# A change to a kernel

A Trainium2 kernel in Tile for eight cores. Each change is traced through the code before it is run; then its result is given, and at the end why.

## The inputs

From the reference program:

~~~python
kernel_name = 'mk_prb_d1_jaxref_r4_488456'
_drawn_inputs = setup_float32
def setup_float32(seed: int=0):
    np.random.seed(seed)
    _w = jnp.asarray
    def _L0_attn_setup():
        import jax, jax.numpy as jnp
        import numpy as np
        B, L, D = (4, 1024, 256)
        LN_EPS = 1e-05
        SCAN_EPS = 1e-08
        key = jax.random.key(0)
        ks = jax.random.split(key, 5)
        s = 1.0 / np.sqrt(D)
        return {'X': jax.random.normal(ks[0], (B, L, D), dtype=jnp.float32), 'Wa': jax.random.normal(ks[1], (D, D), dtype=jnp.float32) * s, 'ba': jnp.zeros((D,), dtype=jnp.float32), 'Wb': jax.random.normal(ks[2], (D, D), dtype=jnp.float32) * s, 'bb': jnp.zeros((D,), dtype=jnp.float32), 'Wc': jax.random.normal(ks[3], (D, D), dtype=jnp.float32) * s, 'bc': jnp.zeros((D,), dtype=jnp.float32), 'gamma': jnp.ones((D,), dtype=jnp.float32), 'beta': jnp.zeros((D,), dtype=jnp.float32), 'h0': jax.random.normal(ks[4], (1, D), dtype=jnp.float32)}
    _L0_attn_in = _L0_attn_setup()
    def _L0_ffn_setup():
        import jax, jax.numpy as jnp
        import numpy as np
        EMB = 256
        FF = 4 * EMB
        def _ternary(w):
            scale = jnp.maximum(jnp.mean(jnp.abs(w)), 1e-08)
            w_t = jnp.clip(jnp.round(w / scale), -1.0, 1.0)
            return w + jax.lax.stop_gradient(w_t - w)
        key = jax.random.key(0)
        kx, k1, k2, kb1, kb2 = jax.random.split(key, 5)
        x = jax.random.normal(kx, (4, 512, EMB), dtype=jnp.float32)
        lim1 = 1.0 / np.sqrt(EMB)
        lim2 = 1.0 / np.sqrt(FF)
        W1 = jax.random.uniform(k1, (FF, EMB), jnp.float32, -lim1, lim1)
        b1 = jax.random.uniform(kb1, (FF,), jnp.float32, -lim1, lim1)
        W2 = jax.random.uniform(k2, (EMB, FF), jnp.float32, -lim2, lim2)
        b2 = jax.random.uniform(kb2, (EMB,), jnp.float32, -lim2, lim2)
        return {'x': x, 'W1': W1, 'b1': b1, 'W2': W2, 'b2': b2}
    _L0_ffn_in = _L0_ffn_setup()
    _d = {'L0_attn_X': _L0_attn_in['X'], 'L0_attn_Wa': _L0_attn_in['Wa'], 'L0_attn_ba': _L0_attn_in['ba'], 'L0_attn_Wb': _L0_attn_in['Wb'], 'L0_attn_bb': _L0_attn_in['bb'], 'L0_attn_Wc': _L0_attn_in['Wc'], 'L0_attn_bc': _L0_attn_in['bc'], 'L0_attn_gamma': _L0_attn_in['gamma'], 'L0_attn_beta': _L0_attn_in['beta'], 'L0_attn_h0': _L0_attn_in['h0'], 'L0_ffn_W1': _L0_ffn_in['W1'], 'L0_ffn_b1': _L0_ffn_in['b1'], 'L0_ffn_W2': _L0_ffn_in['W2'], 'L0_ffn_b2': _L0_ffn_in['b2']}
    _x0 = _d['L0_attn_X']
    _d['L0_attn_X'] = jax.random.normal(jax.random.fold_in(jax.random.key(0), 1), (4, 1024, 256), dtype=_x0.dtype)
    del _x0
    return _d
def setup_float32(seed=0):
    import zlib
    import numpy as np
    out = dict(_drawn_inputs(seed))
    spreads = {'L0_attn_ba': (0.0, 0.8),
     'L0_attn_bb': (0.0, 2.0),
     'L0_attn_bc': (0.0, 2.0),
     'L0_attn_gamma': (1.0, 0.6),
     'L0_attn_beta': (0.0, 0.8)}
    factors = {'L0_attn_Wa': 8.0,
     'L0_attn_Wb': 8.0,
     'L0_attn_Wc': 8.0,
     'L0_attn_h0': 39.373,
     'L0_ffn_b1': 24.272,
     'L0_ffn_b2': 64.0}
    for name, (base, spread) in spreads.items():
        noise = np.random.default_rng([zlib.crc32(name.encode()), seed]).standard_normal(out[name].shape)
        drawn = base * np.exp(spread * noise) if base else spread * noise
        out[name] = jnp.asarray(drawn.astype(out[name].dtype))
    for name, factor in factors.items():
        out[name] = (out[name] * factor).astype(out[name].dtype)
    return out
def setup_inputs():
    return {k: jnp.asarray(v).astype(jnp.bfloat16) for k, v in setup_float32(0).items()}
~~~

## The kernel

This version passes the check below.

~~~python
import math
import concourse.tile as tile
from concourse import masks, mybir
from concourse.replica_groups import get_cc_xor_peer_info
EPS = 1e-5
SCAN_EPS = 1e-8
NEG_LN_SCAN_EPS = -math.log(SCAN_EPS)
def input_shard_spec():
    return {"L0_attn_X": (("core_a", "core_b"), "hbm", None)}
def kernel(tc, ins, outs):
    nc = tc.nc
    dt = mybir.dt
    bf, f32, u16, i16 = dt.bfloat16, dt.float32, dt.uint16, dt.int16
    A = mybir.AluOpType
    AF = mybir.ActivationFunctionType
    ET = mybir.EngineType
    x_in = ins["L0_attn_X"]
    out = outs[0]
    with (
        tc.sbuf_pool(name="sb", bufs=1) as sb,
        tc.psum_pool(name="ps", bufs=1) as ps,
    ):
        x = sb.tile([128, 4, 256], bf, name="x")
        xr = x_in[0].rearrange("(j p) d -> p j d", p=128)
        nc.sync.dma_start(out=x[:, 0:2, :], in_=xr[:, 0:2, :])
        nc.scalar.dma_start(out=x[:, 2:4, :], in_=xr[:, 2:4, :])
        vraw = sb.tile([20, 128], bf, name="vraw")
        def vec(eng, name, row, n):
            src = ins[name]
            src = src[0] if len(src.shape) == 2 else src
            eng.dma_start(out=vraw[row : row + n, :], in_=src.rearrange("(r c) -> r c", c=128))
        wn = {}
        def load_w(eng, key, nm):
            wn[key] = sb.tile([128, 2, 256], bf, name="wn_" + key)
            eng.dma_start(out=wn[key][:], in_=ins[nm].rearrange("(t p) d -> p t d", p=128))
        load_w(nc.sync, "a", "L0_attn_Wa")
        vec(nc.scalar, "L0_attn_gamma", 6, 2)
        vec(nc.scalar, "L0_attn_beta", 8, 2)
        vec(nc.sync, "L0_attn_ba", 0, 2)
        vec(nc.gpsimd, "L0_attn_bb", 2, 2)
        vec(nc.gpsimd, "L0_attn_bc", 4, 2)
        vec(nc.gpsimd, "L0_attn_h0", 10, 2)
        vec(nc.gpsimd, "L0_ffn_b1", 12, 8)
        w1 = sb.tile([128, 8, 256], bf, name="w1")
        nc.scalar.dma_start(out=w1[:], in_=ins["L0_ffn_W1"].rearrange("(t p) d -> p t d", p=128))
        load_w(nc.sync, "b", "L0_attn_Wb")
        w2 = sb.tile([128, 2, 1024], bf, name="w2")
        nc.sync.dma_start(out=w2[:], in_=ins["L0_ffn_W2"].rearrange("(t p) f -> p t f", p=128))
        load_w(nc.sync, "c", "L0_attn_Wc")
        b2r = sb.tile([1, 256], bf, name="b2r")
        nc.sync.dma_start(out=b2r[:], in_=ins["L0_ffn_b2"].rearrange("(o d) -> o d", o=1))
        ident = sb.tile([128, 128], bf, name="ident")
        masks.make_identity(nc, ident[:])
        ones = sb.tile([128, 128], f32, name="ones")
        nc.vector.memset(ones[:], 1.0)
        onesb = sb.tile([128, 128], bf, name="onesb")
        nc.vector.memset(onesb[:], 1.0)
        zeros = sb.tile([128, 512], f32, name="zeros")
        nc.gpsimd.memset(zeros[:], 0.0)
        mhalf = sb.tile([128, 1], f32, name="mhalf")
        nc.vector.memset(mhalf[:], -0.5)
        every = sb.tile([128, 2, 4, 4, 256], bf, name="every")
        cin = sb.tile([128, 2], f32, name="cin")
        hin = sb.tile([128, 2], f32, name="hin")
        fo = sb.tile([128, 4, 256], bf, name="fo")
        st = sb.tile([128, 4, 6], f32, name="st")
        mv = sb.tile([128, 4, 2], f32, name="mv")
        vz = sb.tile([128, 4], f32, name="vz")
        vx = sb.tile([128, 4], f32, name="vx")
        rz = sb.tile([128, 4], f32, name="rz")
        rx = sb.tile([128, 4], f32, name="rx")
        z = sb.tile([128, 4, 256], bf, name="z")
        xn = sb.tile([128, 4, 256], bf, name="xn")
        r = sb.tile([128, 4, 256], f32, name="r")
        for g in range(2):
            for j in (2 * g, 2 * g + 1):
                nc.vector.bn_stats(out=st[:, j, :], in_=x[:, j, :])
                nc.vector.bn_aggr(out=mv[:, j, :], in_=st[:, j : j + 1, :])
            sl = slice(2 * g, 2 * g + 2)
            nc.vector.tensor_scalar(out=vz[:, sl], in0=mv[:, sl, 1], scalar1=1.0 + EPS, scalar2=EPS * EPS, op0=A.mult, op1=A.add)
            nc.gpsimd.tensor_tensor(out=rz[:, sl], in0=vz[:, sl], in1=mhalf[:].broadcast_to([128, 2]), op=A.pow)
        for j in range(4):
            nc.vector.tensor_scalar(out=z[:, j, :], in0=x[:, j, :], scalar1=mv[:, j, 0:1], scalar2=rz[:, j : j + 1], op0=A.subtract, op1=A.mult)
        nc.vector.tensor_scalar(out=vx[:], in0=mv[:, :, 1], scalar1=EPS, scalar2=None, op0=A.add)
        nc.gpsimd.tensor_tensor(out=rx[:], in0=vx[:], in1=mhalf[:].broadcast_to([128, 4]), op=A.pow)
        wT = {}
        def turn_w(key, copy):
            t = ps.tile([128, 2, 256], bf, tag="T", bufs=2, name="t_w" + key)
            for k in range(2):
                for e in range(2):
                    nc.tensor.transpose(t[:, k, e * 128 : (e + 1) * 128], wn[key][:, e, k * 128 : (k + 1) * 128], ident[:])
            wT[key] = sb.tile([128, 2, 256], bf, name="wT_" + key)
            copy(wT[key][:], t[:])
        turn_w("a", nc.scalar.copy)
        tv = ps.tile([128, 20], bf, tag="T", bufs=2, name="tv")
        nc.tensor.transpose(tv[:], vraw[:], ident[0:20, 0:20])
        vT = sb.tile([128, 20], f32, name="vT")
        nc.vector.tensor_copy(vT[:], tv[:])
        ba, bb, bc, gam, bet, h0, b1 = (vT[:, a:b] for a, b in ((0, 2), (2, 4), (4, 6), (6, 8), (8, 10), (10, 12), (12, 20)))
        nba = sb.tile([128, 2], f32, name="nba")
        nc.vector.tensor_scalar(out=nba[:], in0=ba, scalar1=-1.0, scalar2=None, op0=A.mult)
        zT = sb.tile([128, 2, 512], bf, name="zT")
        tz = ps.tile([128, 2, 512], bf, tag="T", bufs=2, name="tz")
        for j in range(4):
            for k in range(2):
                nc.tensor.transpose(tz[:, k, j * 128 : (j + 1) * 128], z[:, j, k * 128 : (k + 1) * 128], ident[:])
        for k in range(2):
            nc.vector.tensor_scalar(out=zT[:, k, :], in0=tz[:, k, :], scalar1=gam[:, k : k + 1], scalar2=bet[:, k : k + 1], op0=A.mult, op1=A.add)
        def project(key, tag):
            res = []
            for e in range(2):
                t = ps.tile([128, 512], f32, tag=tag, bufs=2, name=f"p_{key}{e}")
                for k in range(2):
                    nc.tensor.matmul(t[:], lhsT=wT[key][:, k, e * 128 : (e + 1) * 128], rhs=zT[:, k, :], start=k == 0, stop=k == 1)
                res.append(t)
            return res
        pa = project("a", "A")
        cs, msg = [], sb.tile([128, 2], f32, name="msg")
        for e in range(2):
            sp = sb.tile([128, 512], f32, name=f"sp{e}")
            nc.scalar.activation(sp[:], pa[e][:], AF.Softplus, bias=nba[:, e : e + 1], scale=-1.0)
            c = sb.tile([128, 512], f32, name=f"cs{e}")
            nc.vector.tensor_tensor_scan(c[:], sp[:], zeros[:], 0.0, A.add, A.add)
            nc.vector.tensor_scalar(out=msg[:, e : e + 1], in0=c[:, 511:512], scalar1=-1.0, scalar2=NEG_LN_SCAN_EPS, op0=A.mult, op1=A.add)
            cs.append(c)
        turn_w("b", nc.scalar.copy)
        pb = project("b", "B")
        hend = sb.tile([128, 2], f32, name="hend")
        with tc.collective(replica_groups=[list(range(8))], shared_outs=[every[:], cin[:], hin[:]], sems=6) as cc:
            s_c, s_h = cc.sems[0], cc.sems[1]
            s_out = cc.sems[2:6]
            cc.wait_entry_barrier(synchronizes=[every[:], cin[:], hin[:]])
            def to(arm, xor):
                pi = get_cc_xor_peer_info(arm.logical, xor)
                return dict(pid=pi.peer_pid, routing_id=pi.peer_routing_id, dma_engine_mask=pi.peer_dma_mask)
            def engines_from(arm, xor):
                return bin(get_cc_xor_peer_info(arm.logical ^ xor, xor).peer_dma_mask).count("1")
            for arm in tc.SwitchCoreId([ET.Pool], n=128):
                if arm.logical % 2 == 0:
                    nc.gpsimd.memset(cin[:], NEG_LN_SCAN_EPS)
                    nc.gpsimd.tensor_copy(hin[:], h0)
                    cc.remote_dma(cin[:], msg[:], remote_sem=s_c, **to(arm, 1))
                else:
                    cc.wait_inc(s_c, engines_from(arm, 1), acquire=[cin[:]])
                    cc.wait_inc(s_h, engines_from(arm, 1), acquire=[hin[:]])
            a_sb, w_sb = [], []
            for e in range(2):
                t = sb.tile([128, 512], f32, name=f"a{e}")
                nc.scalar.activation(t[:], pa[e][:], AF.Sigmoid, bias=ba[:, e : e + 1])
                a_sb.append(t)
            for e in range(2):
                t = sb.tile([128, 512], f32, name=f"w{e}")
                nc.scalar.activation(t[:], cs[e][:], AF.Sigmoid, bias=cin[:, e : e + 1], scale=-1.0)
                w_sb.append(t)
            h_sb = []
            for e in range(2):
                u = sb.tile([128, 512], f32, name=f"u{e}")
                nc.vector.scalar_tensor_tensor(out=u[:], in0=pb[e][:], scalar=bb[:, e : e + 1], in1=w_sb[e][:], op0=A.add, op1=A.mult)
                t = sb.tile([128, 512], f32, name=f"h{e}")
                nc.vector.tensor_tensor_scan(t[:], a_sb[e][:], u[:], hin[:, e : e + 1], A.mult, A.add)
                nc.vector.tensor_copy(hend[:, e : e + 1], t[:, 511:512])
                h_sb.append(t)
            for arm in tc.SwitchCoreId([ET.Pool], n=128):
                if arm.logical % 2 == 0:
                    cc.remote_dma(hin[:], hend[:], remote_sem=s_h, **to(arm, 1))
            turn_w("c", nc.vector.tensor_copy)
            pc = project("c", "C")
            y_sb = []
            for e in range(2):
                t = sb.tile([128, 512], bf, name=f"y{e}")
                nc.vector.scalar_tensor_tensor(out=t[:], in0=pc[e][:], scalar=bc[:, e : e + 1], in1=h_sb[e][:], op0=A.add, op1=A.mult)
                y_sb.append(t)
            for j in range(4):
                nc.gpsimd.tensor_scalar(out=xn[:, j, :], in0=x[:, j, :], scalar1=mv[:, j, 0:1], scalar2=rx[:, j : j + 1], op0=A.subtract, op1=A.mult)
            xT = sb.tile([128, 2, 512], bf, name="xT")
            tx = ps.tile([128, 2, 512], bf, tag="T", bufs=2, name="tx")
            for j in range(4):
                for k in range(2):
                    nc.tensor.transpose(tx[:, k, j * 128 : (j + 1) * 128], xn[:, j, k * 128 : (k + 1) * 128], ident[:])
            nc.scalar.copy(xT[:], tx[:])
            inv = {}
            for key, w in (("1", w1), ("2", w2)):
                aw = sb.tile([128, 2048], bf, name="aw" + key)
                flat = w[:].rearrange("p a b -> p (a b)")
                nc.vector.tensor_scalar(out=aw[:].bitcast(u16), in0=flat.bitcast(u16), scalar1=0x7FFF, scalar2=None, op0=A.bitwise_and)
                sp_ = ps.tile([128, 2], f32, tag="T", bufs=2, name="sum" + key)
                for q in range(16):
                    nc.tensor.matmul(sp_[:, 0:1], lhsT=aw[:, q * 128 : (q + 1) * 128], rhs=onesb[:, 0:1], start=q == 0, stop=q == 15)
                part = sb.tile([128, 1], f32, name="part" + key)
                nc.vector.tensor_copy(part[:], sp_[:, 0:1])
                nc.tensor.matmul(sp_[:, 1:2], lhsT=ones[:], rhs=part[:], start=True, stop=True)
                sc = sb.tile([128, 1], f32, name="sc" + key)
                nc.vector.tensor_scalar(out=sc[:], in0=sp_[:, 1:2], scalar1=1.0 / 262144.0, scalar2=1e-8, op0=A.mult, op1=A.max)
                inv[key] = sb.tile([128, 1], f32, name="inv" + key)
                nc.vector.reciprocal(inv[key][:], sc[:])
            def ternary(dst, src, key, nm):
                q = sb.tile([128, 1024], i16, tag="q", bufs=2, name=nm)
                nc.vector.tensor_scalar(out=q[:], in0=src, scalar1=inv[key][:], scalar2=1.0, op0=A.mult, op1=A.min)
                nc.vector.tensor_scalar(out=dst, in0=q[:], scalar1=-1.0, scalar2=None, op0=A.max)
            w1T = sb.tile([128, 2, 1024], bf, name="w1T")
            for k in range(2):
                t = ps.tile([128, 1024], bf, tag="T", bufs=2, name=f"t_w1{k}")
                for f in range(8):
                    nc.tensor.transpose(t[:, f * 128 : (f + 1) * 128], w1[:, f, k * 128 : (k + 1) * 128], ident[:])
                ternary(w1T[:, k, :], t[:], "1", f"q1{k}")
            hT = sb.tile([128, 8, 512], bf, name="hT")
            for f in range(8):
                ph = ps.tile([128, 512], f32, tag="A", bufs=2, name=f"ph{f}")
                for k in range(2):
                    nc.tensor.matmul(ph[:], lhsT=w1T[:, k, f * 128 : (f + 1) * 128], rhs=xT[:, k, :], start=k == 0, stop=k == 1)
                nc.scalar.activation(hT[:, f, :], ph[:], AF.Gelu, bias=b1[:, f : f + 1])
            w2T = sb.tile([128, 8, 256], bf, name="w2T")
            for q in range(2):
                t = ps.tile([128, 1024], bf, tag="T", bufs=2, name=f"t_w2{q}")
                for f in range(4):
                    for e in range(2):
                        o = f * 256 + e * 128
                        nc.tensor.transpose(t[:, o : o + 128], w2[:, e, (4 * q + f) * 128 : (4 * q + f + 1) * 128], ident[:])
                ternary(w2T[:, 4 * q : 4 * q + 4, :].rearrange("p a b -> p (a b)"), t[:], "2", f"q2{q}")
            for j in range(4):
                nc.gpsimd.tensor_tensor(out=r[:, j, :], in0=x[:, j, :], in1=xn[:, j, :], op=A.add)
            acc = []
            for c in range(2):
                t = ps.tile([128, 2, 256], f32, tag="B", bufs=2, name=f"acc{c}")
                nc.tensor.matmul(t[:], lhsT=onesb[0:1, :], rhs=b2r[0:1, None, :].broadcast_to([1, 2, 256]), start=True, stop=False, skip_group_check=True)
                acc.append(t)
            for f in range(8):
                for j in range(4):
                    nc.tensor.matmul(acc[j // 2][:, j % 2, :], lhsT=hT[:, f, j * 128 : (j + 1) * 128], rhs=w2T[:, f, :], start=False, stop=False, skip_group_check=True)
            for c in range(2):
                for e in range(2):
                    for jj in range(2):
                        j = 2 * c + jj
                        nc.tensor.matmul(acc[c][:, jj, e * 128 : (e + 1) * 128], lhsT=y_sb[e][:, j * 128 : (j + 1) * 128], rhs=ident[:], start=False, stop=e == 1, skip_group_check=True)
                nc.vector.tensor_tensor(out=fo[:, 2 * c : 2 * c + 2, :], in0=acc[c][:], in1=r[:, 2 * c : 2 * c + 2, :], op=A.add)
            ov = out.rearrange("b (h j p) d -> h p b j d", h=2, p=128)
            for arm in tc.SwitchCoreId([ET.Pool, ET.SP], n=128):
                rank = arm.logical % 8
                if rank != 0:
                    for c in range(2):
                        sl = slice(2 * c, 2 * c + 2)
                        cc.remote_dma(every[:, rank % 2, rank // 2, sl, :], fo[:, sl, :], remote_sem=s_out[2 * (rank % 2) + c], **to(arm, rank))
                else:
                    for c in range(2):
                        sl = slice(2 * c, 2 * c + 2)
                        nc.sync.dma_start(out=ov[0][:, 0, sl, :], in_=fo[:, sl, :])
                    for h in range(2):
                        for c in range(2):
                            sl = slice(2 * c, 2 * c + 2)
                            n = sum(engines_from(arm, 2 * b + h) for b in range(4) if 2 * b + h)
                            cc.wait_inc(s_out[2 * h + c], n, acquire=[every[:, h, :, sl, :]])
                            for b in range(4):
                                if 2 * b + h:
                                    nc.sync.dma_start(out=ov[h][:, b, sl, :], in_=every[:, h, b, sl, :])
~~~

## The check

Each version is built for the chip and then run in the instruction-level simulator with its race detector on. The run must end, and the outputs must be finite and agree with the reference within bounds. A version can fail by a data race, a semaphore race, a deadlock, NaN or inf, wrong values, a read of memory that it has not written, or a refusal by the build. The simulator fills memory that was never written with NaN and refuses most reads of bytes that still belong to an earlier tile. Tile gives a tile its slot at its first write; tiles of one tag take their slots in the order in which the code first writes them, while other ready work may be reordered; a deadlock over slots is found when the kernel is built. The race detector takes semaphore waits and drains, with what follows from them, as order. Queue order serves between TensorE's matmuls and transposes, except in the row-tile case below; on another engine it does not order a compute instruction's write after an earlier compute instruction's read, whatever the distance. It also counts as data races, when nothing orders them, two engines on one PSUM bank and 32-partition quadrant, reads included; two matmuls from different row tiles of one tiling mode into one bank and quadrant; and two Pool instructions in which different Q7 cores both read or both write the same 16 partitions, the cores being counted from each operand's start partition. A wait on an engine's compute instruction covers its earlier compute instructions. Most reads of SBUF or PSUM bytes last written under another tensor's name are refused, padding included.

## Change 1, to the kernel above

~~~diff
--- before.py
+++ after.py
@@ -4,15 +4,23 @@
 from concourse.replica_groups import get_cc_xor_peer_info
 EPS = 1e-5
 SCAN_EPS = 1e-8
-NEG_LN_SCAN_EPS = -math.log(SCAN_EPS)
+HALF_NEG_LN_SCAN_EPS = -0.5 * math.log(SCAN_EPS)
+ALL = ("core_a", "core_b", "hbm")
 def input_shard_spec():
-    return {"L0_attn_X": (("core_a", "core_b"), "hbm", None)}
+    return {
+        "L0_attn_X": (("core_a", "core_b"), "hbm", None),
+        "L0_attn_Wb": (ALL, None),
+        "L0_attn_Wc": (ALL, None),
+        "L0_ffn_W1": (ALL, None),
+        "L0_ffn_W2": (None, ALL),
+    }
 def kernel(tc, ins, outs):
     nc = tc.nc
     dt = mybir.dt
     bf, f32, u16, i16 = dt.bfloat16, dt.float32, dt.uint16, dt.int16
     A = mybir.AluOpType
     AF = mybir.ActivationFunctionType
+    AX = mybir.AxisListType
     ET = mybir.EngineType
     x_in = ins["L0_attn_X"]
     out = outs[0]
@@ -20,230 +28,280 @@
         tc.sbuf_pool(name="sb", bufs=1) as sb,
         tc.psum_pool(name="ps", bufs=1) as ps,
     ):
-        x = sb.tile([128, 4, 256], bf, name="x")
-        xr = x_in[0].rearrange("(j p) d -> p j d", p=128)
-        nc.sync.dma_start(out=x[:, 0:2, :], in_=xr[:, 0:2, :])
-        nc.scalar.dma_start(out=x[:, 2:4, :], in_=xr[:, 2:4, :])
-        vraw = sb.tile([20, 128], bf, name="vraw")
-        def vec(eng, name, row, n):
-            src = ins[name]
-            src = src[0] if len(src.shape) == 2 else src
-            eng.dma_start(out=vraw[row : row + n, :], in_=src.rearrange("(r c) -> r c", c=128))
-        wn = {}
-        def load_w(eng, key, nm):
-            wn[key] = sb.tile([128, 2, 256], bf, name="wn_" + key)
-            eng.dma_start(out=wn[key][:], in_=ins[nm].rearrange("(t p) d -> p t d", p=128))
-        load_w(nc.sync, "a", "L0_attn_Wa")
-        vec(nc.scalar, "L0_attn_gamma", 6, 2)
-        vec(nc.scalar, "L0_attn_beta", 8, 2)
-        vec(nc.sync, "L0_attn_ba", 0, 2)
-        vec(nc.gpsimd, "L0_attn_bb", 2, 2)
-        vec(nc.gpsimd, "L0_attn_bc", 4, 2)
-        vec(nc.gpsimd, "L0_attn_h0", 10, 2)
-        vec(nc.gpsimd, "L0_ffn_b1", 12, 8)
-        w1 = sb.tile([128, 8, 256], bf, name="w1")
-        nc.scalar.dma_start(out=w1[:], in_=ins["L0_ffn_W1"].rearrange("(t p) d -> p t d", p=128))
-        load_w(nc.sync, "b", "L0_attn_Wb")
-        w2 = sb.tile([128, 2, 1024], bf, name="w2")
-        nc.sync.dma_start(out=w2[:], in_=ins["L0_ffn_W2"].rearrange("(t p) f -> p t f", p=128))
-        load_w(nc.sync, "c", "L0_attn_Wc")
-        b2r = sb.tile([1, 256], bf, name="b2r")
-        nc.sync.dma_start(out=b2r[:], in_=ins["L0_ffn_b2"].rearrange("(o d) -> o d", o=1))
-        ident = sb.tile([128, 128], bf, name="ident")
-        masks.make_identity(nc, ident[:])
-        ones = sb.tile([128, 128], f32, name="ones")
-        nc.vector.memset(ones[:], 1.0)
-        onesb = sb.tile([128, 128], bf, name="onesb")
-        nc.vector.memset(onesb[:], 1.0)
-        zeros = sb.tile([128, 512], f32, name="zeros")
-        nc.gpsimd.memset(zeros[:], 0.0)
-        mhalf = sb.tile([128, 1], f32, name="mhalf")
-        nc.vector.memset(mhalf[:], -0.5)
         every = sb.tile([128, 2, 4, 4, 256], bf, name="every")
-        cin = sb.tile([128, 2], f32, name="cin")
-        hin = sb.tile([128, 2], f32, name="hin")
-        fo = sb.tile([128, 4, 256], bf, name="fo")
-        st = sb.tile([128, 4, 6], f32, name="st")
-        mv = sb.tile([128, 4, 2], f32, name="mv")
-        vz = sb.tile([128, 4], f32, name="vz")
-        vx = sb.tile([128, 4], f32, name="vx")
-        rz = sb.tile([128, 4], f32, name="rz")
-        rx = sb.tile([128, 4], f32, name="rx")
-        z = sb.tile([128, 4, 256], bf, name="z")
-        xn = sb.tile([128, 4, 256], bf, name="xn")
-        r = sb.tile([128, 4, 256], f32, name="r")
-        for g in range(2):
-            for j in (2 * g, 2 * g + 1):
-                nc.vector.bn_stats(out=st[:, j, :], in_=x[:, j, :])
-                nc.vector.bn_aggr(out=mv[:, j, :], in_=st[:, j : j + 1, :])
-            sl = slice(2 * g, 2 * g + 2)
-            nc.vector.tensor_scalar(out=vz[:, sl], in0=mv[:, sl, 1], scalar1=1.0 + EPS, scalar2=EPS * EPS, op0=A.mult, op1=A.add)
-            nc.gpsimd.tensor_tensor(out=rz[:, sl], in0=vz[:, sl], in1=mhalf[:].broadcast_to([128, 2]), op=A.pow)
-        for j in range(4):
-            nc.vector.tensor_scalar(out=z[:, j, :], in0=x[:, j, :], scalar1=mv[:, j, 0:1], scalar2=rz[:, j : j + 1], op0=A.subtract, op1=A.mult)
-        nc.vector.tensor_scalar(out=vx[:], in0=mv[:, :, 1], scalar1=EPS, scalar2=None, op0=A.add)
-        nc.gpsimd.tensor_tensor(out=rx[:], in0=vx[:], in1=mhalf[:].broadcast_to([128, 4]), op=A.pow)
-        wT = {}
-        def turn_w(key, copy):
-            t = ps.tile([128, 2, 256], bf, tag="T", bufs=2, name="t_w" + key)
-            for k in range(2):
-                for e in range(2):
-                    nc.tensor.transpose(t[:, k, e * 128 : (e + 1) * 128], wn[key][:, e, k * 128 : (k + 1) * 128], ident[:])
-            wT[key] = sb.tile([128, 2, 256], bf, name="wT_" + key)
-            copy(wT[key][:], t[:])
-        turn_w("a", nc.scalar.copy)
-        tv = ps.tile([128, 20], bf, tag="T", bufs=2, name="tv")
-        nc.tensor.transpose(tv[:], vraw[:], ident[0:20, 0:20])
-        vT = sb.tile([128, 20], f32, name="vT")
-        nc.vector.tensor_copy(vT[:], tv[:])
-        ba, bb, bc, gam, bet, h0, b1 = (vT[:, a:b] for a, b in ((0, 2), (2, 4), (4, 6), (6, 8), (8, 10), (10, 12), (12, 20)))
-        nba = sb.tile([128, 2], f32, name="nba")
-        nc.vector.tensor_scalar(out=nba[:], in0=ba, scalar1=-1.0, scalar2=None, op0=A.mult)
-        zT = sb.tile([128, 2, 512], bf, name="zT")
-        tz = ps.tile([128, 2, 512], bf, tag="T", bufs=2, name="tz")
-        for j in range(4):
-            for k in range(2):
-                nc.tensor.transpose(tz[:, k, j * 128 : (j + 1) * 128], z[:, j, k * 128 : (k + 1) * 128], ident[:])
-        for k in range(2):
-            nc.vector.tensor_scalar(out=zT[:, k, :], in0=tz[:, k, :], scalar1=gam[:, k : k + 1], scalar2=bet[:, k : k + 1], op0=A.mult, op1=A.add)
-        def project(key, tag):
-            res = []
-            for e in range(2):
-                t = ps.tile([128, 512], f32, tag=tag, bufs=2, name=f"p_{key}{e}")
-                for k in range(2):
-                    nc.tensor.matmul(t[:], lhsT=wT[key][:, k, e * 128 : (e + 1) * 128], rhs=zT[:, k, :], start=k == 0, stop=k == 1)
-                res.append(t)
-            return res
-        pa = project("a", "A")
-        cs, msg = [], sb.tile([128, 2], f32, name="msg")
-        for e in range(2):
-            sp = sb.tile([128, 512], f32, name=f"sp{e}")
-            nc.scalar.activation(sp[:], pa[e][:], AF.Softplus, bias=nba[:, e : e + 1], scale=-1.0)
-            c = sb.tile([128, 512], f32, name=f"cs{e}")
-            nc.vector.tensor_tensor_scan(c[:], sp[:], zeros[:], 0.0, A.add, A.add)
-            nc.vector.tensor_scalar(out=msg[:, e : e + 1], in0=c[:, 511:512], scalar1=-1.0, scalar2=NEG_LN_SCAN_EPS, op0=A.mult, op1=A.add)
-            cs.append(c)
-        turn_w("b", nc.scalar.copy)
-        pb = project("b", "B")
-        hend = sb.tile([128, 2], f32, name="hend")
-        with tc.collective(replica_groups=[list(range(8))], shared_outs=[every[:], cin[:], hin[:]], sems=6) as cc:
-            s_c, s_h = cc.sems[0], cc.sems[1]
-            s_out = cc.sems[2:6]
-            cc.wait_entry_barrier(synchronizes=[every[:], cin[:], hin[:]])
+        parts = sb.tile([128, 8, 2], f32, name="parts")
+        wbc = sb.tile([128, 8, 2, 64], bf, name="wbc")
+        wall = [sb.tile([128, 8, 256], bf, name=f"wall{i}") for i in range(2)]
+        cin = [sb.tile([128, 1], f32, name=f"cin{e}") for e in range(2)]
+        hin = [sb.tile([128, 1], f32, name=f"hin{e}") for e in range(2)]
+        remote = [t[:] for t in (every, parts, wbc, *wall, *cin, *hin)]
+        with (
+            tc.manual_schedule(engines={ET.PE, ET.DVE, ET.Activation, ET.Pool, ET.SP}),
+            tc.collective(replica_groups=[list(range(8))], shared_outs=remote, sems=12) as cc,
+        ):
+            s_part, s_bc = cc.sems[0], cc.sems[1]
+            s_w, s_c, s_h, s_out = cc.sems[2:4], cc.sems[4:6], cc.sems[6:8], cc.sems[8:12]
             def to(arm, xor):
                 pi = get_cc_xor_peer_info(arm.logical, xor)
                 return dict(pid=pi.peer_pid, routing_id=pi.peer_routing_id, dma_engine_mask=pi.peer_dma_mask)
             def engines_from(arm, xor):
                 return bin(get_cc_xor_peer_info(arm.logical ^ xor, xor).peer_dma_mask).count("1")
+            x = sb.tile([128, 4, 256], bf, name="x")
+            xr = x_in[0].rearrange("(j p) d -> p j d", p=128)
+            nc.sync.dma_start(out=x[:, 0:2, :], in_=xr[:, 0:2, :])
+            nc.scalar.dma_start(out=x[:, 2:4, :], in_=xr[:, 2:4, :])
+            wraw = sb.tile([128, 512], bf, name="wraw")
+            nc.sync.dma_start(out=wraw[:, 0:256], in_=ins["L0_ffn_W1"][:, :])
+            nc.scalar.dma_start(out=wraw[:, 256:512].rearrange("p (t f) -> p t f", t=2), in_=ins["L0_ffn_W2"].rearrange("(t p) f -> p t f", p=128))
+            wna = sb.tile([128, 2, 256], bf, name="wna")
+            nc.sync.dma_start(out=wna[:], in_=ins["L0_attn_Wa"].rearrange("(t p) d -> p t d", p=128))
+            bcraw = sb.tile([64, 256], bf, name="bcraw")
+            nc.sync.dma_start(out=bcraw[0:32, :], in_=ins["L0_attn_Wb"][:, :])
+            nc.sync.dma_start(out=bcraw[32:64, :], in_=ins["L0_attn_Wc"][:, :])
+            vA = sb.tile([6, 128], bf, name="vA")
+            vB = sb.tile([12, 128], bf, name="vB")
+            rows = sb.tile([1, 2, 256], bf, name="rows")
+            def vec(eng, dst, name, row, n):
+                src = ins[name]
+                src = src[0] if len(src.shape) == 2 else src
+                eng.dma_start(out=dst[row : row + n, :], in_=src.rearrange("(r c) -> r c", c=128))
+            onesb = sb.tile([128, 128], bf, name="onesb")
+            nc.vector.memset(onesb[:], 1.0)
+            ident = sb.tile([128, 128], bf, name="ident")
+            masks.make_identity(nc, ident[:])
+            mhalf = sb.tile([128, 1], f32, name="mhalf")
+            nc.vector.memset(mhalf[:], -0.5)
+            ones = sb.tile([128, 128], f32, name="ones")
+            nc.vector.memset(ones[:], 1.0)
+            zeros = sb.tile([128, 512], f32, name="zeros")
+            nc.vector.memset(zeros[:], 0.0)
+            junk = sb.tile([128, 1], f32, name="junk")
+            nc.scalar.activation(junk[:], mhalf[:], AF.Softplus)
+            cc.wait_entry_barrier(synchronizes=remote)
+            vec(nc.gpsimd, vA, "L0_attn_gamma", 0, 2)
+            vec(nc.gpsimd, vA, "L0_attn_beta", 2, 2)
+            vec(nc.gpsimd, vA, "L0_attn_ba", 4, 2)
+            nc.sync.dma_start(out=rows[:, 0, :], in_=ins["L0_attn_bb"].rearrange("(o d) -> o d", o=1))
+            vec(nc.sync, vB, "L0_attn_h0", 0, 2)
+            vec(nc.sync, vB, "L0_attn_bc", 2, 2)
+            vec(nc.sync, vB, "L0_ffn_b1", 4, 8)
+            nc.sync.dma_start(out=rows[:, 1, :], in_=ins["L0_ffn_b2"].rearrange("(o d) -> o d", o=1))
+            warm = ps.tile([128, 512], f32, tag="C", bufs=2, name="warm")
+            for _ in range(7):
+                nc.tensor.matmul(warm[:], lhsT=onesb[:], rhs=onesb[:, None, :].broadcast_to([128, 4, 128]), start=True, stop=True)
+            st = sb.tile([128, 4, 6], f32, name="st")
+            mv = sb.tile([128, 4, 2], f32, name="mv")
+            vz = sb.tile([128, 4], f32, name="vz")
+            vx = sb.tile([128, 4], f32, name="vx")
+            rz = sb.tile([128, 4], f32, name="rz")
+            rx = sb.tile([128, 4], f32, name="rx")
+            mz = sb.tile([128, 1], f32, name="mz")
+            z = [sb.tile([128, 256], bf, name=f"z{j}") for j in range(4)]
+            xn = sb.tile([128, 4, 256], bf, name="xn")
+            def stats(j):
+                nc.vector.bn_stats(out=st[:, j, :], in_=x[:, j, :])
+                nc.vector.bn_aggr(out=mv[:, j, :], in_=st[:, j : j + 1, :])
+            def rstd_z(g):
+                sl = slice(2 * g, 2 * g + 2)
+                nc.vector.tensor_scalar(out=vz[:, sl], in0=mv[:, sl, 1], scalar1=1.0 + EPS, scalar2=EPS * EPS, op0=A.mult, op1=A.add)
+                nc.gpsimd.tensor_tensor(out=rz[:, sl], in0=vz[:, sl], in1=mhalf[:].broadcast_to([128, 2]), op=A.pow)
+            def norm(eng, dst, j, rs):
+                eng.tensor_scalar(out=dst, in0=x[:, j, :], scalar1=mv[:, j, 0:1], scalar2=rs[:, j : j + 1], op0=A.subtract, op1=A.mult)
+            tw = ps.tile([128, 512], bf, tag="W", bufs=1, name="tw")
+            sums = ps.tile([128, 4], f32, tag="S", bufs=1, name="sums")
+            part = sb.tile([128, 2], f32, name="part")
+            aw = sb.tile([128, 512], bf, name="aw")
+            stats(0)
+            stats(1)
+            rstd_z(0)
+            stats(2)
+            nc.vector.tensor_scalar(out=aw[:].bitcast(u16), in0=wraw[:].bitcast(u16), scalar1=0x7FFF, scalar2=None, op0=A.bitwise_and)
+            for k in range(2):
+                nc.tensor.transpose(tw[:, k * 128 : (k + 1) * 128], wraw[:, k * 128 : (k + 1) * 128], ident[:])
+            for t in range(2):
+                nc.tensor.transpose(tw[:, 256 + t * 128 : 384 + t * 128], wraw[:, 256 + t * 128 : 384 + t * 128], ident[:])
+            for i in range(2):
+                for q in range(2):
+                    nc.tensor.matmul(sums[:, i : i + 1], lhsT=aw[:, (2 * i + q) * 128 : (2 * i + q + 1) * 128], rhs=onesb[:, 0:1], start=q == 0, stop=q == 1)
+            stats(3)
+            rstd_z(1)
+            nc.vector.tensor_copy(part[:], sums[:, 0:2])
+            cc.remote_dma_broadcast_einops(parts[:], part[:], remote_sem=s_part, repeat="R p f -> S p R f")
+            twa = ps.tile([128, 2, 256], bf, tag="T", bufs=2, name="twa")
+            for k in range(2):
+                for e in range(2):
+                    nc.tensor.transpose(twa[:, k, e * 128 : (e + 1) * 128], wna[:, e, k * 128 : (k + 1) * 128], ident[:])
+            waT = sb.tile([128, 2, 256], bf, name="waT")
+            nc.scalar.copy(waT[:], twa[:])
+            tbc = ps.tile([128, 2, 64], bf, tag="T", bufs=2, name="tbc")
+            for k in range(2):
+                nc.tensor.transpose(tbc[:, k, :], bcraw[:, k * 128 : (k + 1) * 128], ident[0:64, 0:64])
+            mbc = sb.tile([128, 2, 64], bf, name="mbc")
+            nc.scalar.copy(mbc[:], tbc[:])
+            cc.remote_dma_broadcast_einops(wbc[:], mbc[:], remote_sem=s_bc, repeat="R p k f -> S p R k f")
+            norm(nc.vector, z[0][:], 0, rz)
+            norm(nc.vector, z[1][:], 1, rz)
+            nc.vector.tensor_scalar(out=vx[:], in0=mv[:, :, 1], scalar1=EPS, scalar2=None, op0=A.add)
+            nc.gpsimd.tensor_tensor(out=rx[:], in0=vx[:], in1=mhalf[:].broadcast_to([128, 4]), op=A.pow)
+            nc.vector.scalar_tensor_tensor(out=mz[:], in0=mv[:, 3, 0:1], scalar=-1.0, in1=rz[:, 3:4], op0=A.mult, op1=A.mult)
+            norm(nc.vector, z[2][:], 2, rz)
+            nc.scalar.activation(z[3][:], x[:, 3, :], AF.Identity, bias=mz[:], scale=rz[:, 3:4])
+            tvA = ps.tile([128, 6], bf, tag="A", bufs=2, name="tvA")
+            nc.tensor.transpose(tvA[:], vA[:], ident[0:6, 0:6])
+            vAT = sb.tile([128, 6], f32, name="vAT")
+            nc.vector.tensor_copy(vAT[:], tvA[:])
+            gam, bet, ba = vAT[:, 0:2], vAT[:, 2:4], vAT[:, 4:6]
+            bah = sb.tile([128, 2, 2], f32, name="bah")
+            nc.vector.tensor_scalar(out=bah[:, 0, :], in0=ba, scalar1=-1.0, scalar2=None, op0=A.mult)
+            nc.vector.tensor_scalar(out=bah[:, 1, :], in0=ba, scalar1=0.5, scalar2=None, op0=A.mult)
+            zT = [sb.tile([128, 512], bf, name=f"zT{k}") for k in range(2)]
+            tz = [ps.tile([128, 512], bf, tag="T", bufs=2, name=f"tz{k}") for k in range(2)]
+            for j in range(4):
+                for k in range(2):
+                    nc.tensor.transpose(tz[k][:, j * 128 : (j + 1) * 128], z[j][:, k * 128 : (k + 1) * 128], ident[:])
+            nc.vector.tensor_scalar(out=zT[0][:], in0=tz[0][:], scalar1=gam[:, 0:1], scalar2=bet[:, 0:1], op0=A.mult, op1=A.add)
+            nc.scalar.activation(zT[1][:], tz[1][:], AF.Identity, bias=bet[:, 1:2], scale=gam[:, 1:2])
+            pa = []
+            for e in range(2):
+                t = ps.tile([128, 512], f32, tag="A", bufs=2, name=f"pa{e}")
+                for k in range(2):
+                    nc.tensor.matmul(t[:], lhsT=waT[:, k, e * 128 : (e + 1) * 128], rhs=zT[k][:], start=k == 0, stop=k == 1)
+                pa.append(t)
+            cc.wait_inc(s_part, 16, acquire=[parts[:]])
+            tot = sb.tile([128, 2], f32, name="tot")
+            nc.vector.tensor_reduce(out=tot[:], in_=parts[:].rearrange("p r w -> p w r"), op=A.add, axis=AX.X)
+            nc.tensor.matmul(sums[:, 2:4], lhsT=ones[:], rhs=tot[:], start=True, stop=True)
+            sc = sb.tile([128, 2], f32, name="sc")
+            nc.vector.tensor_scalar(out=sc[:], in0=sums[:, 2:4], scalar1=1.0 / 262144.0, scalar2=1e-8, op0=A.mult, op1=A.max)
+            inv = sb.tile([128, 2], f32, name="inv")
+            nc.vector.reciprocal(inv[:], sc[:])
+            norm(nc.gpsimd, xn[:, 2, :], 2, rx)
+            for i in range(2):
+                q = sb.tile([128, 256], i16, name=f"q{i}")
+                nc.vector.tensor_scalar(out=q[:], in0=tw[:, 256 * i : 256 * i + 256], scalar1=inv[:, i : i + 1], scalar2=1.0, op0=A.mult, op1=A.min)
+                wt = sb.tile([128, 256], bf, name=f"wt{i}")
+                nc.vector.tensor_scalar(out=wt[:], in0=q[:], scalar1=-1.0, scalar2=None, op0=A.max)
+                cc.remote_dma_broadcast_einops(wall[i][:], wt[:], remote_sem=s_w[i], repeat="R p f -> S p R f")
+            norm(nc.vector, xn[:, 0, :], 0, rx)
+            norm(nc.vector, xn[:, 1, :], 1, rx)
+            cs, sp = [], []
+            spsum = sb.tile([128, 2], f32, name="spsum")
+            msg = sb.tile([128, 2], f32, name="msg")
+            tvB = ps.tile([128, 12], bf, tag="S", bufs=1, name="tvB")
+            nc.tensor.transpose(tvB[:], vB[:], ident[0:12, 0:12])
+            vBT = sb.tile([128, 12], f32, name="vBT")
+            nc.vector.tensor_copy(vBT[:], tvB[:])
+            h0, bc, b1 = vBT[:, 0:2], vBT[:, 2:4], vBT[:, 4:12]
+            for e in range(2):
+                t = sb.tile([128, 512], f32, name=f"sp{e}")
+                nc.scalar.activation(t[:], pa[e][:], AF.Softplus, bias=bah[:, 0, e : e + 1], scale=-1.0, accum_out=spsum[:, e : e + 1])
+                c = sb.tile([128, 512], f32, name=f"cs{e}")
+                nc.vector.tensor_tensor_scan(c[:], t[:], zeros[:], 0.0, A.add, A.add)
+                cs.append(c)
+                nc.gpsimd.tensor_scalar(out=msg[:, e : e + 1], in0=spsum[:, e : e + 1], scalar1=-0.5, scalar2=HALF_NEG_LN_SCAN_EPS, op0=A.mult, op1=A.add)
+                for arm in tc.SwitchCoreId([ET.Pool], n=128):
+                    if arm.logical % 2 == 0:
+                        nc.gpsimd.memset(cin[e][:], HALF_NEG_LN_SCAN_EPS)
+                        cc.remote_dma(cin[e][:], msg[:, e : e + 1], remote_sem=s_c[e], **to(arm, 1))
+                    else:
+                        cc.wait_inc(s_c[e], engines_from(arm, 1), acquire=[cin[e][:]])
+            norm(nc.gpsimd, xn[:, 3, :], 3, rx)
             for arm in tc.SwitchCoreId([ET.Pool], n=128):
                 if arm.logical % 2 == 0:
-                    nc.gpsimd.memset(cin[:], NEG_LN_SCAN_EPS)
-                    nc.gpsimd.tensor_copy(hin[:], h0)
-                    cc.remote_dma(cin[:], msg[:], remote_sem=s_c, **to(arm, 1))
-                else:
-                    cc.wait_inc(s_c, engines_from(arm, 1), acquire=[cin[:]])
-                    cc.wait_inc(s_h, engines_from(arm, 1), acquire=[hin[:]])
-            a_sb, w_sb = [], []
-            for e in range(2):
-                t = sb.tile([128, 512], f32, name=f"a{e}")
-                nc.scalar.activation(t[:], pa[e][:], AF.Sigmoid, bias=ba[:, e : e + 1])
-                a_sb.append(t)
-            for e in range(2):
-                t = sb.tile([128, 512], f32, name=f"w{e}")
-                nc.scalar.activation(t[:], cs[e][:], AF.Sigmoid, bias=cin[:, e : e + 1], scale=-1.0)
-                w_sb.append(t)
-            h_sb = []
-            for e in range(2):
-                u = sb.tile([128, 512], f32, name=f"u{e}")
-                nc.vector.scalar_tensor_tensor(out=u[:], in0=pb[e][:], scalar=bb[:, e : e + 1], in1=w_sb[e][:], op0=A.add, op1=A.mult)
-                t = sb.tile([128, 512], f32, name=f"h{e}")
-                nc.vector.tensor_tensor_scan(t[:], a_sb[e][:], u[:], hin[:, e : e + 1], A.mult, A.add)
-                nc.vector.tensor_copy(hend[:, e : e + 1], t[:, 511:512])
-                h_sb.append(t)
-            for arm in tc.SwitchCoreId([ET.Pool], n=128):
-                if arm.logical % 2 == 0:
-                    cc.remote_dma(hin[:], hend[:], remote_sem=s_h, **to(arm, 1))
-            turn_w("c", nc.vector.tensor_copy)
-            pc = project("c", "C")
-            y_sb = []
-            for e in range(2):
-                t = sb.tile([128, 512], bf, name=f"y{e}")
-                nc.vector.scalar_tensor_tensor(out=t[:], in0=pc[e][:], scalar=bc[:, e : e + 1], in1=h_sb[e][:], op0=A.add, op1=A.mult)
-                y_sb.append(t)
-            for j in range(4):
-                nc.gpsimd.tensor_scalar(out=xn[:, j, :], in0=x[:, j, :], scalar1=mv[:, j, 0:1], scalar2=rx[:, j : j + 1], op0=A.subtract, op1=A.mult)
-            xT = sb.tile([128, 2, 512], bf, name="xT")
-            tx = ps.tile([128, 2, 512], bf, tag="T", bufs=2, name="tx")
+                    for e in range(2):
+                        nc.gpsimd.tensor_scalar(out=hin[e][:], in0=h0[:, e : e + 1], scalar1=2.0, scalar2=None, op0=A.mult)
+            cc.wait_inc(s_bc, 16, acquire=[wbc[:]])
+            onesr = onesb[0:1, None, :].broadcast_to([1, 4, 128])
+            def project(off, tag, name, bias):
+                res = []
+                for e in range(2):
+                    t = ps.tile([128, 512], f32, tag=tag, bufs=2, name=f"{name}{e}")
+                    for k in range(2):
+                        nc.tensor.matmul(t[:], lhsT=wbc[:, 4 * e : 4 * e + 4, k, off : off + 32], rhs=zT[k][:], start=k == 0, stop=k == 1 and not bias)
+                    if bias:
+                        nc.tensor.matmul(t[:], lhsT=rows[:, 0, e * 128 : (e + 1) * 128], rhs=onesr, start=False, stop=True)
+                    res.append(t)
+                return res
+            pb = project(0, "B", "pb", True)
+            tx = ps.tile([128, 2, 512], bf, tag="W", bufs=1, name="tx")
             for j in range(4):
                 for k in range(2):
                     nc.tensor.transpose(tx[:, k, j * 128 : (j + 1) * 128], xn[:, j, k * 128 : (k + 1) * 128], ident[:])
-            nc.scalar.copy(xT[:], tx[:])
-            inv = {}
-            for key, w in (("1", w1), ("2", w2)):
-                aw = sb.tile([128, 2048], bf, name="aw" + key)
-                flat = w[:].rearrange("p a b -> p (a b)")
-                nc.vector.tensor_scalar(out=aw[:].bitcast(u16), in0=flat.bitcast(u16), scalar1=0x7FFF, scalar2=None, op0=A.bitwise_and)
-                sp_ = ps.tile([128, 2], f32, tag="T", bufs=2, name="sum" + key)
-                for q in range(16):
-                    nc.tensor.matmul(sp_[:, 0:1], lhsT=aw[:, q * 128 : (q + 1) * 128], rhs=onesb[:, 0:1], start=q == 0, stop=q == 15)
-                part = sb.tile([128, 1], f32, name="part" + key)
-                nc.vector.tensor_copy(part[:], sp_[:, 0:1])
-                nc.tensor.matmul(sp_[:, 1:2], lhsT=ones[:], rhs=part[:], start=True, stop=True)
-                sc = sb.tile([128, 1], f32, name="sc" + key)
-                nc.vector.tensor_scalar(out=sc[:], in0=sp_[:, 1:2], scalar1=1.0 / 262144.0, scalar2=1e-8, op0=A.mult, op1=A.max)
-                inv[key] = sb.tile([128, 1], f32, name="inv" + key)
-                nc.vector.reciprocal(inv[key][:], sc[:])
-            def ternary(dst, src, key, nm):
-                q = sb.tile([128, 1024], i16, tag="q", bufs=2, name=nm)
-                nc.vector.tensor_scalar(out=q[:], in0=src, scalar1=inv[key][:], scalar2=1.0, op0=A.mult, op1=A.min)
-                nc.vector.tensor_scalar(out=dst, in0=q[:], scalar1=-1.0, scalar2=None, op0=A.max)
-            w1T = sb.tile([128, 2, 1024], bf, name="w1T")
-            for k in range(2):
-                t = ps.tile([128, 1024], bf, tag="T", bufs=2, name=f"t_w1{k}")
-                for f in range(8):
-                    nc.tensor.transpose(t[:, f * 128 : (f + 1) * 128], w1[:, f, k * 128 : (k + 1) * 128], ident[:])
-                ternary(w1T[:, k, :], t[:], "1", f"q1{k}")
+            xT = sb.tile([128, 2, 512], bf, name="xT")
+            nc.vector.tensor_copy(xT[:], tx[:])
+            pc = project(32, "C", "pc", False)
+            a_sb, w_sb = [], []
+            for e in range(2):
+                t = sb.tile([128, 512], f32, name=f"ta{e}")
+                nc.scalar.activation(t[:], pa[e][:], AF.Tanh, bias=bah[:, 1, e : e + 1], scale=0.5)
+                a = sb.tile([128, 512], f32, name=f"a{e}")
+                nc.gpsimd.tensor_scalar(out=a[:], in0=t[:], scalar1=0.5, scalar2=0.5, op0=A.mult, op1=A.add)
+                a_sb.append(a)
+                t = sb.tile([128, 512], f32, name=f"tw{e}")
+                nc.scalar.activation(t[:], cs[e][:], AF.Tanh, bias=cin[e][:], scale=-0.5)
+                w_sb.append(t)
+            h_sb, y_sb = [], []
+            for e in range(2):
+                u = sb.tile([128, 512], f32, name=f"u{e}")
+                nc.vector.scalar_tensor_tensor(out=u[:], in0=w_sb[e][:], scalar=1.0, in1=pb[e][:], op0=A.add, op1=A.mult)
+                for arm in tc.SwitchCoreId([ET.Pool], n=128):
+                    if arm.logical % 2:
+                        cc.wait_inc(s_h[e], engines_from(arm, 1), acquire=[hin[e][:]])
+                t = sb.tile([128, 512], f32, name=f"h{e}")
+                nc.vector.tensor_tensor_scan(t[:], a_sb[e][:], u[:], hin[e][:], A.mult, A.add)
+                h_sb.append(t)
+                for arm in tc.SwitchCoreId([ET.Pool], n=128):
+                    if arm.logical % 2 == 0:
+                        cc.remote_dma(hin[e][:], t[:, 511:512], remote_sem=s_h[e], **to(arm, 1))
+            for i in range(2):
+                cc.wait_inc(s_w[i], 16, acquire=[wall[i][:]])
             hT = sb.tile([128, 8, 512], bf, name="hT")
-            for f in range(8):
+            acc = [ps.tile([128, 2, 256], f32, tag="T", bufs=2, name=f"acc{c}") for c in range(2)]
+            def ffn1(f):
                 ph = ps.tile([128, 512], f32, tag="A", bufs=2, name=f"ph{f}")
                 for k in range(2):
-                    nc.tensor.matmul(ph[:], lhsT=w1T[:, k, f * 128 : (f + 1) * 128], rhs=xT[:, k, :], start=k == 0, stop=k == 1)
+                    nc.tensor.matmul(ph[:], lhsT=wall[0][:, f, k * 128 : (k + 1) * 128], rhs=xT[:, k, :], start=k == 0, stop=k == 1)
                 nc.scalar.activation(hT[:, f, :], ph[:], AF.Gelu, bias=b1[:, f : f + 1])
-            w2T = sb.tile([128, 8, 256], bf, name="w2T")
-            for q in range(2):
-                t = ps.tile([128, 1024], bf, tag="T", bufs=2, name=f"t_w2{q}")
-                for f in range(4):
-                    for e in range(2):
-                        o = f * 256 + e * 128
-                        nc.tensor.transpose(t[:, o : o + 128], w2[:, e, (4 * q + f) * 128 : (4 * q + f + 1) * 128], ident[:])
-                ternary(w2T[:, 4 * q : 4 * q + 4, :].rearrange("p a b -> p (a b)"), t[:], "2", f"q2{q}")
-            for j in range(4):
-                nc.gpsimd.tensor_tensor(out=r[:, j, :], in0=x[:, j, :], in1=xn[:, j, :], op=A.add)
-            acc = []
+            def ffn2(f):
+                for j in range(4):
+                    nc.tensor.matmul(acc[j // 2][:, j % 2, :], lhsT=hT[:, f, j * 128 : (j + 1) * 128], rhs=wall[1][:, f, :], start=False, stop=False, skip_group_check=True)
             for c in range(2):
-                t = ps.tile([128, 2, 256], f32, tag="B", bufs=2, name=f"acc{c}")
-                nc.tensor.matmul(t[:], lhsT=onesb[0:1, :], rhs=b2r[0:1, None, :].broadcast_to([1, 2, 256]), start=True, stop=False, skip_group_check=True)
-                acc.append(t)
-            for f in range(8):
+                sl = slice(2 * c, 2 * c + 2)
+                nc.tensor.matmul(acc[c][:], lhsT=onesb[0:1, :], rhs=rows[:, 1:2, :].broadcast_to([1, 2, 256]), start=True, stop=False, skip_group_check=True)
+                nc.tensor.matmul(acc[c][:], lhsT=ident[:], rhs=x[:, sl, :], start=False, stop=False, skip_group_check=True)
+                nc.tensor.matmul(acc[c][:], lhsT=ident[:], rhs=xn[:, sl, :], start=False, stop=False, skip_group_check=True)
+            ffn1(0)
+            ffn1(1)
+            for f in range(2, 8):
+                ffn1(f)
+                ffn2(f - 2)
+            ffn2(6)
+            ffn2(7)
+            for e in range(2):
+                t = sb.tile([128, 512], bf, name=f"y{e}")
+                for c in range(2):
+                    sl = slice(256 * c, 256 * c + 256)
+                    nc.vector.scalar_tensor_tensor(out=t[:, sl], in0=pc[e][:, sl], scalar=bc[:, e : e + 1], in1=h_sb[e][:, sl], op0=A.add, op1=A.mult)
+                y_sb.append(t)
+            wc_half = sb.tile([128, 128], bf, name="ident_half")
+            nc.gpsimd.tensor_scalar(out=wc_half[:], in0=ident[:], scalar1=0.5, scalar2=None, op0=A.mult)
+            for e in range(2):
                 for j in range(4):
-                    nc.tensor.matmul(acc[j // 2][:, j % 2, :], lhsT=hT[:, f, j * 128 : (j + 1) * 128], rhs=w2T[:, f, :], start=False, stop=False, skip_group_check=True)
-            for c in range(2):
-                for e in range(2):
-                    for jj in range(2):
-                        j = 2 * c + jj
-                        nc.tensor.matmul(acc[c][:, jj, e * 128 : (e + 1) * 128], lhsT=y_sb[e][:, j * 128 : (j + 1) * 128], rhs=ident[:], start=False, stop=e == 1, skip_group_check=True)
-                nc.vector.tensor_tensor(out=fo[:, 2 * c : 2 * c + 2, :], in0=acc[c][:], in1=r[:, 2 * c : 2 * c + 2, :], op=A.add)
+                    nc.tensor.matmul(acc[j // 2][:, j % 2, e * 128 : (e + 1) * 128], lhsT=y_sb[e][:, j * 128 : (j + 1) * 128], rhs=wc_half[:], start=False, stop=e == 1, skip_group_check=True)
+            fo = [sb.tile([128, 2, 256], bf, name=f"fo{c}") for c in range(2)]
+            nc.scalar.copy(fo[0][:], acc[0][:])
+            nc.vector.tensor_copy(fo[1][:], acc[1][:])
             ov = out.rearrange("b (h j p) d -> h p b j d", h=2, p=128)
             for arm in tc.SwitchCoreId([ET.Pool, ET.SP], n=128):
                 rank = arm.logical % 8
                 if rank != 0:
                     for c in range(2):
                         sl = slice(2 * c, 2 * c + 2)
-                        cc.remote_dma(every[:, rank % 2, rank // 2, sl, :], fo[:, sl, :], remote_sem=s_out[2 * (rank % 2) + c], **to(arm, rank))
+                        cc.remote_dma(every[:, rank % 2, rank // 2, sl, :], fo[c][:], remote_sem=s_out[2 * (rank % 2) + c], **to(arm, rank))
                 else:
                     for c in range(2):
                         sl = slice(2 * c, 2 * c + 2)
-                        nc.sync.dma_start(out=ov[0][:, 0, sl, :], in_=fo[:, sl, :])
+                        nc.sync.dma_start(out=ov[0][:, 0, sl, :], in_=fo[c][:])
                     for h in range(2):
                         for c in range(2):
                             sl = slice(2 * c, 2 * c + 2)
~~~

### Trace

1. The diff, in order.
- Constants and `input_shard_spec`: half of the log constant, and Wb, Wc, W1, W2 now arrive split over the eight cores.
- Shared buffers: `every`, `parts`, `wbc`, `wall[0..1]`, `cin[0..1]`, `hin[0..1]`; sems go from 6 to 12; `manual_schedule` covers all five engines.
- Loads: `wraw`, `wna`, `bcraw`, `vA`, `vB`, `rows` replace the whole-weight loads.
- Warm-up: seven matmuls into `warm`, tag C.
- Statistics, weight transposes `tw` (tag W, bufs 1), absolute sums in `sums` (tag S, bufs 1).
- Broadcasts of `part`, `mbc`, `wt` on `s_part`, `s_bc`, `s_w`.
- `twa`, `tbc`, `tz0`, `tz1` in tag T; `tvA`, `pa` in A; `tvB` in S; `pb` in B; `tx` in W; `pc` in C.
- Sigmoids become tanh with halves; `hin` carries 2h; `ident_half` restores the scale.
- FFN: `ph` in A, `acc` now in T; `fo` is two tiles.

2. Shard shapes. W1 is 1024x256, so one eighth is 128x256 and fills `wraw[:, 0:256]`. W2 is 256x1024 split on columns, giving 256x128; `"(t p) f -> p t f"` gives [128, 2, 128], which fills columns 256:512. Wb and Wc give 32x256 each, into rows 0:32 and 32:64 of `bcraw`. The shapes agree.

3. Do the gathered weights keep their order? `lhsT=wbc[:, 4 * e : 4 * e + 4, k, off : off + 32]` takes four ranks of 32 columns, 128 in all. For e=1 that is ranks 4 to 7, rows 128:256 of Wb. `wall[0][:, f, k*128:...]` is W1 block f transposed. `wall[1][:, f, :]` is W2's column block f, with t=0 and t=1 as output halves. These indices close.

4. Half-scaled algebra. `spsum` is the total softplus S, and `msg` is (-S - ln eps)/2. The tanh argument is -0.5*cs + cin, half of the sigmoid's argument, so tanh + 1 is twice the sigmoid. `u` is therefore doubled, `hin` is 2*h0 on even cores and the doubled end state on odd ones, and 0.5 in `ident_half` restores y. `pb` gets its bias by the `rows` matmul with K=1. The values close.

5. Absolute sums. Four columns of `aw` feed `sums[:, i : i + 1]`, two matmuls each. The second group's `start` clears the bank's bits after the first group has ended, and the PSUM page of the Trainium skill says data stays. `tot` sums eight ranks and `ones` sums partitions; 1/262144 matches 1024*256. It closes.

6. Semaphore counts. `wait_inc(s_part, 16, ...)`, `s_bc` and both `s_w` use 16 for an eight-rank broadcast; the helper's increments are not printed, so the count is not decided here. `s_c[e]` and `s_h[e]` each have one sender to one odd core and use `engines_from(arm, 1)`. `s_out` keeps its former counts, with one transfer per peer, half and c.

7. PSUM space. Every tag of the single pool `ps`, with its `bufs`:
- C: `tag="C", bufs=2` (`warm`, `pc0`, `pc1`): 512 fp32 = 2048 B, two banks.
- W: `tag="W", bufs=1` (`tw` 1024 B, `tx` 2*512*2 = 2048 B): one bank.
- S: `tag="S", bufs=1` (`sums` 16 B, `tvB` 24 B, padded to a bank): one bank.
- T: `tag="T", bufs=2` (largest `acc`, 2*256*4 = 2048 B): two banks.
- A: `tag="A", bufs=2` (`pa`, `ph`): two banks.
- B: `tag="B", bufs=2` (`pb`): two banks.

The sum is 2+1+1+2+2+2 = 10 banks, 20480 B per partition. The PSUM page of the Trainium skill gives 8 banks of 2 KiB, 16384 B. The passing kernel had T, A, B, C at two each, exactly 8.

8. Can the total be smaller? Could `warm` be outside C, or W and S share? `warm` is already counted in C. W and S are distinct tag strings, so they have distinct slots. All six tags belong to one `tc.psum_pool(name="ps", bufs=1)` that stays open to the end, and slots are per tag, sized to the largest tile. No pool closes in between to give banks back. Padding to a bank also prevents `sums` from sitting beside another tile. Even with one slot left unused by lifetime, nothing printed lets a tag's bank pass to another tag. The over-subscription stands by two banks.

9. Slot cycles, if space were found. T goes `twa`, `tbc`, `tz0`, `tz1`, `acc0`, `acc1`: `twa` and `tbc` are released by ACT copies written before the z transposes need them, and `tz` by the zT writes. A goes `tvA`, `pa0`, `pa1`, `ph0`: `pa1` needs the `vAT` copy, which precedes it, and `ph0` needs the Tanh read of `pa`, written earlier on ACT. `tx` needs both `q` reads of `tw`, written earlier on DVE. `tvB` needs the `sc` read of `sums`, also earlier. No cycle appears.

10. Cross-core waits. Even cores send `cin` without waiting for `cin` or `hin` from the odd partner; odd Pool waits for `s_c[0]`, then `s_c[1]`, and later `s_h[e]`. Even cores' scans need only their own `hin` write. The dependence runs from even to odd only, so no ring forms.

11. Operand legality. Pool's `msg`, `a`, `xn`, `ident_half` and `hin` read and write SBUF only. The two `scalar_tensor_tensor` forms that read PSUM have one PSUM tensor each, `pb` or `pc`. Matmul outputs are at most 512 fp32. Transposes write bf16 from bf16. These close.

12. SBUF is not near its limit: `every` is 16 KiB, `wall` 8 KiB in all, and roughly twenty 2 KiB fp32 tiles follow, so the refusal would not come from there.

13. Weighing. The only certain fault is the PSUM total: six tags ask for ten banks where eight exist. It is met at allocation during the build, before any data movement, so it precedes whatever the unseen broadcast counts could do. The forecast is a refusal for lack of PSUM space; the remaining doubt is whether the pool reserves every tag's slots for its whole life.

Verdict before the run: the build refuses it (chance of passing: 7 in 100).

### Result

The version was refused by the build.

~~~text
AssertionError: matmul: the stationary operand (lhsT) lowers to [[1024, 128], [128, 4], [1, 32]], which must be a [K, M] pattern with exactly one free dimension (got 3 dims including the partition dim); slice or rearrange lhsT so its free dims merge (the compiler back end: "RHS AP can only have one free dimension")
~~~

## Trying a fix

The build wants a stationary operand with one free dimension and got three dimensions: [1024, 128] are the partitions of wbc (8*2*64 elements a row), [128, 4] the ranks, [1, 32] one rank's columns. Change 1 set this off with `lhsT=wbc[:, 4 * e : 4 * e + 4, k, off : off + 32]`: k and the Wb/Wc halves lie between ranks, so the step is 128, not 32, and nothing merges. Both project calls share it; no other lhsT does. One repair is to place the four ranks' columns side by side. A local copy into wbl after s_bc does so and leaves the broadcast's pattern alone. Step 7 also found ten PSUM banks; folding W and S into B, T and C leaves eight.

~~~diff
--- before.py
+++ after.py
@@ -108,6 +108,6 @@
             def norm(eng, dst, j, rs):
                 eng.tensor_scalar(out=dst, in0=x[:, j, :], scalar1=mv[:, j, 0:1], scalar2=rs[:, j : j + 1], op0=A.subtract, op1=A.mult)
-            tw = ps.tile([128, 512], bf, tag="W", bufs=1, name="tw")
-            sums = ps.tile([128, 4], f32, tag="S", bufs=1, name="sums")
+            tw = ps.tile([128, 512], bf, tag="B", bufs=2, name="tw")
+            sums = ps.tile([128, 4], f32, tag="B", bufs=2, name="sums")
             part = sb.tile([128, 2], f32, name="part")
             aw = sb.tile([128, 512], bf, name="aw")
@@ -188,5 +188,5 @@
             spsum = sb.tile([128, 2], f32, name="spsum")
             msg = sb.tile([128, 2], f32, name="msg")
-            tvB = ps.tile([128, 12], bf, tag="S", bufs=1, name="tvB")
+            tvB = ps.tile([128, 12], bf, tag="C", bufs=2, name="tvB")
             nc.tensor.transpose(tvB[:], vB[:], ident[0:12, 0:12])
             vBT = sb.tile([128, 12], f32, name="vBT")
@@ -212,4 +212,7 @@
                         nc.gpsimd.tensor_scalar(out=hin[e][:], in0=h0[:, e : e + 1], scalar1=2.0, scalar2=None, op0=A.mult)
             cc.wait_inc(s_bc, 16, acquire=[wbc[:]])
+            wbl = sb.tile([128, 2, 2, 256], bf, name="wbl")
+            for w in range(2):
+                nc.vector.tensor_copy(wbl[:, w, :, :].rearrange("p k (r f) -> p k r f", f=32), wbc[:, :, :, 32 * w : 32 * w + 32].rearrange("p r k f -> p k r f"))
             onesr = onesb[0:1, None, :].broadcast_to([1, 4, 128])
             def project(off, tag, name, bias):
@@ -218,5 +221,5 @@
                     t = ps.tile([128, 512], f32, tag=tag, bufs=2, name=f"{name}{e}")
                     for k in range(2):
-                        nc.tensor.matmul(t[:], lhsT=wbc[:, 4 * e : 4 * e + 4, k, off : off + 32], rhs=zT[k][:], start=k == 0, stop=k == 1 and not bias)
+                        nc.tensor.matmul(t[:], lhsT=wbl[:, off // 32, k, e * 128 : (e + 1) * 128], rhs=zT[k][:], start=k == 0, stop=k == 1 and not bias)
                     if bias:
                         nc.tensor.matmul(t[:], lhsT=rows[:, 0, e * 128 : (e + 1) * 128], rhs=onesr, start=False, stop=True)
@@ -224,5 +227,5 @@
                 return res
             pb = project(0, "B", "pb", True)
-            tx = ps.tile([128, 2, 512], bf, tag="W", bufs=1, name="tx")
+            tx = ps.tile([128, 2, 512], bf, tag="T", bufs=2, name="tx")
             for j in range(4):
                 for k in range(2):
~~~

Each stationary slice of wbl is 128 contiguous columns in the same rank order, so its pattern has one free dimension. PSUM holds four tags of two banks. The new sharing waits only on earlier work: pb on the q and sc reads, pc on vBT's copy, tx and acc on zT and xT. The copies make DVE wait for s_bc, whose sends come earlier on every core. Risk remains in faults that the trace stop hid, chiefly the manual order and remote counts. Chance of passing: 70 in 100.

The patched version passed the check.

The run confirms that a stationary operand cut from `wbl` is accepted and that the whole patched version passes; it was not run on a chip. The patch cures the fault. It gives up PE's direct read of `wbc` for two DVE copies, the second `tensor_copy` serving `pc`. The tag moves were never tried alone, so the pass confirms neither that ten banks would be refused nor that every move was needed.

## Why change 1 failed

The deciding rule is the message's own: lhsT must be a [K, M] pattern with exactly one free dimension. Free dimensions merge only where the outer step equals the inner count times the inner step, so a right column count is not enough. Before the change, each core loaded whole weights, and `wT[key][:, k, e * 128 : (e + 1) * 128]` was one contiguous run of 128 columns.

On a chip. The build refuses this version, so no program exists and nothing reaches a chip.

The trace in hindsight. Refusal was reached by a wrong cause: the trace decided on PSUM space in steps 7 and 13, while the message names the lhsT pattern. Step 3 looked at that very operand and stopped at "32 columns, 128 in all", without forming its steps.
Step 11 checks operand legality without the stationary operand, so its "These close" does not cover the operand that the build refused.
Step 5's "Four columns of `aw`" is false: the four matmuls read four blocks of 128 columns each. Its result is unchanged.
Step 12's "roughly twenty 2 KiB fp32 tiles" recounts as fifteen (`zeros`, and two each of `sp`, `cs`, `ta`, `a`, `tw`, `u` and `h`). Its conclusion is unchanged.
Step 13, "The only certain fault is the PSUM total", is false: the lhsT was a certain fault, and it is the one that the build reported.
The ten-bank sum recounts as 2+1+1+2+2+2 against eight. No run reported that excess; the patched version asks for eight, with T, A, B and C at two each, and passed.
Step 6's 16 is right: each of the eight senders of a `repeat=` broadcast adds 2 to every receiver's semaphore.
Step 10's "odd Pool waits for `s_c[0]`" is false: `cc.wait_inc` as written here executes nothing and holds no engine, and later reads and writes of the acquired buffers wait for the count. Its "need only their own `hin` write" and "from even to odd only" hold for `cin` and `hin` alone, because `u` reads `pb`, which needs `wbc` from all eight cores.

To carry over. When a matmul's lhsT is a slice over more than one free dimension, such as a gathered weight buffer sliced across ranks, write out its [step, count] list and check that the free dimensions merge into one, besides checking that the column count and order are right.
